# A change to a kernel

A Trainium2 kernel in raw Bass. Each change is traced through the code before it is run; then its result is given, and at the end why.

## The inputs

The reference program's inputs, by name, type and shape:

~~~text
x: float32 [3125, 128]
src: int32 [103125]
dst: int32 [103125]
edge_type_8: int32 [103125]
edge_weight: float32 [103125]
L0_gnn_V: float32 [4, 128, 128]
L0_gnn_w_comp: float32 [8, 4]
L0_gnn_loop_w: float32 [128, 128]
L0_gnn_bias: float32 [128]
L0_gnn_ffn_w: float32 [128, 128]
L0_gnn_ffn_b: float32 [128]
L0_gnn_ln_g: float32 [128]
L0_gnn_ln_b: float32 [128]
L1_gnn_Wq1: float32 [128, 128]
L1_gnn_bq1: float32 [128]
L1_gnn_Wk1: float32 [128, 128]
L1_gnn_bk1: float32 [128]
L1_gnn_Wv1: float32 [128, 128]
L1_gnn_bv1: float32 [128]
L1_gnn_Ws1: float32 [128, 128]
L1_gnn_bs1: float32 [128]
L1_gnn_Wq2: float32 [128, 128]
L1_gnn_bq2: float32 [128]
L1_gnn_Wk2: float32 [128, 128]
L1_gnn_bk2: float32 [128]
L1_gnn_Wv2: float32 [128, 128]
L1_gnn_bv2: float32 [128]
L1_gnn_Ws2: float32 [128, 128]
L1_gnn_bs2: float32 [128]
~~~

## The kernel

This version passes the check below. Parts that the changes do not touch are left out, as marked.

~~~python
from contextlib import ExitStack
import concourse.bass as bass
from concourse import mybir
F32 = mybir.dt.float32
BF16 = mybir.dt.bfloat16
I32 = mybir.dt.int32
U32 = mybir.dt.uint32
ALU = mybir.AluOpType
ACT = mybir.ActivationFunctionType
AX = mybir.AxisListType
NODES, EDGES, D = 3125, 103125, 128
RELS, BASES = 8, 4
HEADS, HD = 2, 64
T = 25
R = NODES // T
EC = EDGES // R
SLOTS = 64
COLS = 34
PAD = COLS * 128
BLOCKS = -(-EDGES // 128)
PAIRS = 63
CW = 500
CH = 7
FIRST = 5
NEG = -1.0e30
FLOOR = -1.0e29
MAGIC = 12582912.0
def widths():
    return [min(CW, NODES - CW * j) for j in range(CH)]
class Steps:
    def __init__(self, eng, sem, done=0):
        self.eng, self.sem, self.done = eng, sem, done
    def __call__(self, ins):
        ins.then_inc(self.sem, 1)
        self.done = self.done + 1
        self.eng.wait_ge(self.sem, self.done)
def is_int(t):
    return isinstance(t, int)
def inside(t):
    return not is_int(t) or 0 <= t < T
def half(t, par):
    if is_int(t):
        return t // 2
    return (t - par) // 2
def wait(eng, sem, value):
    if not is_int(value) or value > 0:
        eng.wait_ge(sem, value)
def build(nc, a, out):
    ctx = ExitStack()
    with ctx:
        ctx.enter_context(nc.allow_non_contiguous_dma(reason="small transposed rows"))
        def dram(name, shape, dt):
            return nc.dram_tensor(name, shape, dt, kind="Internal").ap()
# ... lines 54 to 62 left out
        with kept:
            def sb(name, shape, dt):
                return kept.enter_context(nc.sbuf_tensor(name, shape, dt))
# ... lines 66 to 68 left out
            m["ps"] = [kept.enter_context(nc.psum_tensor(f"ps{i}", [128, 512], F32)) for i in range(8)]
# ... lines 70 to 78 left out
            with ExitStack() as first:
                def sb1(name, shape, dt):
                    return first.enter_context(nc.sbuf_tensor(name, shape, dt))
# ... lines 82 to 99 left out
def prepare(nc, a, m):
    ctx = ExitStack()
    with ctx:
        def sb(name, shape, dt):
            return ctx.enter_context(nc.sbuf_tensor(name, shape, dt))
        def sem(name):
            return ctx.enter_context(nc.semaphore(name))
        ROWS = 4
        x, xT, eye, ones, ps = m["x"], m["xT"], m["eye"], m["ones"], m["ps"]
        V = sb("V", [128, BASES, D], F32)
        comp = sb("comp", [128, RELS * BASES], F32)
        W = sb("W", [128, RELS, D], F32)
# ... lines 112 to 140 left out
        def load_constants(sp):
            def load(to, src):
                sp.dma_start(to, src).then_inc(w_in, 16)
            load(m["loop_w"][:, 0:D], a["L0_gnn_loop_w"])
            load(m["loop_bias"][:, 0:D], a["L0_gnn_bias"].rearrange("(a n) -> a n", a=1))
# ... lines 146 to 158 left out
        W_IN = 16 * (5 + 2 * 10)
        @block.sync
        def _(sp):
            sp.dma_start(x[:, :, :], a["x"].rearrange("(t p) f -> p t f", p=R)).then_inc(x_in, 16)
            sp.dma_start(V[:, :, :], a["L0_gnn_V"].rearrange("b i o -> i b o")).then_inc(v_in, 16)
            sp.dma_start(comp[:, :], a["L0_gnn_w_comp"].rearrange("r b -> (r b)").partition_broadcast(128)).then_inc(v_in, 16)
            sp.dma_start(di[:, :], a["dst"].rearrange("(p n) -> p n", n=EC)).then_inc(e_in, 16)
            sp.dma_start(dn[0:R - 1, :], a["dst"].rearrange("(p n) -> p n", n=EC)[1:R, 0:SLOTS]).then_inc(e_in, 16)
            sp.dma_start(si[:, :], a["src"].rearrange("(p n) -> p n", n=EC)).then_inc(n_in, 16)
            sp.dma_start(ti[:, :], a["edge_type_8"].rearrange("(p n) -> p n", n=EC)).then_inc(n_in, 16)
            sp.dma_start(wf[:, :], a["edge_weight"].rearrange("(p n) -> p n", n=EC)).then_inc(n_in, 16)
# ... lines 170 to 220 left out
        def _(act):
            for n, (g, k) in enumerate(groups):
                act.wait_ge(xt_ps, n + 1)
                nc.scalar.copy(xT[:, g * R:(g + k) * R], ps[n % 2][:, 0:k * R]).then_inc(xt_ok, 1)
            for t in range(T):
                act.wait_ge(rel_ps, t + 1)
# ... lines 227 to 233 left out
            act.wait_ge(f_ps, 1)
            nc.scalar.copy(m["ffnT"][:, :], ps[3][:, 0:D]).then_inc(f_ok, 1)
        @block.vector
        def _(v):
            then = Steps(v, dve)
            V_ = nc.vector
# ... lines 240 to 262 left out
            then(V_.tensor_tensor(junk[:, :], df[:, 0:EC], df[:, SLOTS:EC + SLOTS], ALU.is_equal))
            V_.tensor_reduce(count[:, T + 3:T + 4], junk[:, :], AX.X, ALU.add).then_inc(cnt_ok, 1)
            v.wait_ge(n_in, 48)
            V_.tensor_copy(sf[:, :], si[:, :])
# ... lines 267 to 273 left out
            V_.tensor_copy(srcs[:, :, 1], cf[:, :])
            V_.scalar_tensor_tensor(srcs[:, :, 0], cf[:, :], -float(R), sf[:, :], ALU.mult, ALU.add).then_inc(src_ok, 1)
            v.wait_ge(cnt_ps, 1)
            V_.tensor_copy(m["starts"][:, :], ps[2][:, 0:T + 2])
# ... lines 278 to 285 left out
def message(nc, a, m):
    ctx = ExitStack()
    with ctx:
        def sb(name, shape, dt):
            return ctx.enter_context(nc.sbuf_tensor(name, shape, dt))
        def sem(name):
            return ctx.enter_context(nc.semaphore(name))
        x, xT, eye, ones, iota, starts, ps = (m[k] for k in ("x", "xT", "eye", "ones", "iota", "starts", "ps"))
        G = sb("gathered", [128, 2, COLS, D + 1], F32)
        A = sb("dst_onehot", [128, 2, COLS, R], F32)
        win = [sb(f"window{i}", [128, COLS * 3], F32) for i in range(2)]
        rel = [sb(f"rel_at{i}", [128, COLS], U32) for i in range(2)]
        ell = [sb(f"slots{i}", [128, SLOTS * 2], F32) for i in range(2)]
        eidx = [sb(f"slots_at{i}", [128, 1], U32) for i in range(2)]
        deg = [sb(f"degree{i}", [128, 1], F32) for i in range(2)]
        xt = [sb(f"xT_tile{i}", [128, R], F32) for i in range(2)]
        start = sb("tile_start", [128, 1], F32)
        nodes = sb("tile_nodes", [128, R], F32)
        tri = sb("tri", [128, 128], F32)
        loopw, lbias = m["loop_w"], m["loop_bias"]
        off = sb("unused", [128, SLOTS], F32)
        codes = sb("codes", [128, 2, 2, SLOTS], F32)
        codesT = sb("codesT", [128, 2, 64], BF16)
        iob = sb("iota_b", [128, 128], BF16)
        L = sb("low_onehot", [128, PAIRS, R], BF16)
        H = sb("high_onehot", [128, PAIRS, 2 * T], BF16)
        CT = sb("countsT", [R, T, 2 * PAIRS], F32)
        bias = [sb(f"bias{i}", [128, NODES], F32) for i in range(2)]
        lns = [sb(f"ln{i}", [R, CW], F32) for i in range(2)]
        tiny = sb("tiny", [128, 1], F32)
        spare = sb("spare", [128, 1], F32)
        psA, psS, psC, psT, psK = ps[0:2], ps[2], ps[3:5], ps[5:7], ps[7]
        const, dve, gps = sem("m_const"), sem("dve_m"), sem("pool_m")
        rel_ok, hot_ok, scaled = sem("rel_ok"), sem("hot_ok"), sem("scaled")
        win_in = [sem("win_in0"), sem("win_in1")]
        g_in = [[sem(f"g_in{i}_{part}") for part in range(2)] for i in range(2)]
        PARTS = (COLS // 2, COLS - COLS // 2)
        ell_in = [sem("ell_in0"), sem("ell_in1")]
        out_ok = [sem("bias_out0"), sem("bias_out1")]
        xt_ok, agg, deg_ok, st_ok, eidx_ok = sem("xt_ok_m"), sem("agg"), sem("deg_ok"), sem("st_ok"), sem("eidx_ok")
        codes_ok, codes_ps, lh_ok = sem("codes_ok"), sem("codes_ps"), sem("lh_ok")
        c_ps, c_ok, t_ps, ln_ok, masked, bias_ok = (sem("c_ps"), sem("c_ok"), sem("t_ps"), sem("ln_ok"), sem("masked"),
                                                    sem("bias_ok"))
        ROOTS_AFTER = 17
        SLOTS_AFTER = COLS - 3
        pairs = [min(10, PAIRS - 10 * j) for j in range(CH)]
        cw = widths()
        AFTER = 4
        gain, shift, ffnT, ffnb = m["ln_g"], m["ln_b"], m["ffnT"], m["ffn_b"]
        hrow = [sb(f"m_h_rows{i}", [R, D], F32) for i in range(2)]
        hT = sb("m_hT", [D, R], F32)
        ya = [sb(f"m_y_rows{i}", [R, D], F32) for i in range(2)]
# ... lines 338 to 349 left out
        def _(pool):
            settled = Steps(pool, gps, 1)
            def settle():
                pool.wait_ge(gps, settled.done)
                nc.gpsimd.tensor_tensor(spare[:, :], spare[:, :], spare[:, :], ALU.add).then_inc(gps, 1)
                settled.done = settled.done + 1
            nc.gpsimd.memset(spare[:, :], 0.0)
# ... lines 357 to 361 left out
            def slots(u, par):
                pool.wait_ge(eidx_ok, u + 1)
                if not is_int(u) or u >= 2:
                    pool.wait_ge(codes_ok, u - 1)
                settle()
                nc.gpsimd.indirect_dma_start(out=ell[par][:, :], out_offset=None, in_=m["sources"],
                                             in_offset=bass.IndirectOffsetOnAxis(ap=eidx[par][:, :], axis=0)).then_inc(ell_in[par], 16)
            def root(t, par):
                pool.wait_ge(asked, t - 2)
                nc.gpsimd.tensor_tensor(roots[1 - par][:, :], roots[1 - par][:, :], half_power[:, :], ALU.pow).then_inc(rooted, 1)
# ... lines 372 to 391 left out
        def _(sp):
            def window(t, par):
                at = sp.value_load(m["start_rows"][0:1, bass.ds(t, 1)], min_val=0, max_val=EDGES)
                if not is_int(t) or t >= 2:
                    sp.wait_ge(scaled, (t - 1) * 2)
                    sp.wait_ge(hot_ok, t - 1)
                sp.dma_start(win[par][:, :], m["records"][bass.ds(at, PAD), :].rearrange("(p n) c -> p (n c)", p=128)).then_inc(win_in[par], 16)
            window(0, 0)
            sp.wait_ge(const, 2)
            def step(t, par):
                v = t - 2
                if inside(t + 1):
                    window(t + 1, 1 - par)
                if inside(t - 4):
                    sp.wait_ge(x_ok, t - 3)
                    sp.dma_start(m["x1"][bass.ds((t - 4) * R, R), :], xnew[par][:, :]).then_inc(kept[par], 16)
                if inside(v):
                    sp.wait_ge(bias_ok, (v + 1) * CH)
                    sp.dma_start(m["bias"][bass.ds(v, 1), :, :].rearrange("a p n -> (a p) n"), bias[par][:, :]).then_inc(out_ok[par], 16)
            pipeline_loop(sp, step, AFTER)
            sp.wait_ge(out_ok[0], 16 * ((T + 1) // 2))
# ... lines 413 to 417 left out
        def _(v_):
            V = nc.vector
            V.memset(deg[0][:, :], 0.0)
            V.memset(deg[1][:, :], 0.0)
            V.memset(roots[0][:, :], 1.0)
            V.memset(roots[1][:, :], 1.0)
            V.memset(G[:, :, :, D:D + 1], 1.0)
            V.memset(loopw[:, D:D + 1], 0.0)
            V.memset(lbias[:, D:D + 1], 0.0)
            V.memset(tiny[:, :], 1.0e-37)
            V.tensor_copy(iob[:, :], iota[:, :])
            V.engine_nop().then_inc(const, 1)
            V.tensor_copy(nodes[:, :], iota[:, 0:R]).then_inc(dve, 1)
            v_.wait_ge(dve, 1)
            v_.wait_ge(const, 2)
            def rows_at(t, par):
                v_.wait_ge(win_in[par], (half(t, par) + 1) * 16)
                if not is_int(t) or t >= 2:
                    for part in range(2):
                        v_.wait_ge(g_in[par][part], half(t, par) * (16 * PARTS[part]))
                V.tensor_copy(rel[par][:, :], win[par].rearrange("p (j c) -> p j c", c=3)[:, :, 0]).then_inc(rel_ok, 1)
            def main(t, par, then):
                v_.wait_ge(win_in[par], (half(t, par) + 1) * 16)
                w3 = win[par].rearrange("p (j c) -> p j c", c=3)
                if not is_int(t) or t >= 2:
                    v_.wait_ge(agg, t - 1)
                V.tensor_tensor(A[:, par, :, :], nodes[:, :].unsqueeze(1).to_broadcast([128, COLS, R]),
                                w3[:, :, 1:2].to_broadcast([128, COLS, R]), ALU.is_equal).then_inc(hot_ok, 1)
                v_.wait_ge(hot_ok, t + 1)
                then(V.tensor_scalar_add(nodes[:, :], nodes[:, :], float(R)))
            def onehots(v, par, then):
                v_.wait_ge(ell_in[par], (half(v, par) + 1) * 16)
                wait(v_, codes_ok, v)
                then(V.tensor_scalar(off[:, :], iota[:, 0:SLOTS], deg[par][:, :], -512.0, ALU.is_ge, ALU.mult))
                slot = ell[par].rearrange("p (s c) -> p c s", c=2)
                for k in range(2):
                    last = V.tensor_tensor(codes[:, k, :, :], slot[:, k:k + 1, :].to_broadcast([128, 2, SLOTS]),
                                           off[:, :].unsqueeze(1).to_broadcast([128, 2, SLOTS]), ALU.add)
                then(last)
                V.tensor_scalar_add(codes[:, 1, 1, :], codes[:, 1, 1, :], float(T)).then_inc(codes_ok, 1)
                v_.wait_ge(codes_ps, v + 1)
                wait(v_, lh_ok, v)
                for q in range(2):
                    rows = slice(64 * q, 64 * (q + 1))
                    last = V.tensor_copy(codesT[rows, :, :], psK[rows, 0:256].rearrange("p (k q n) -> p k q n", k=2, q=2)[:, :, q, :])
                then(last)
                if not is_int(v) or v >= 1:
                    v_.wait_ge(c_ps, v * CH)
                V.tensor_tensor(L[:, :, :], iob[:, 0:R].unsqueeze(1).to_broadcast([128, PAIRS, R]),
                                codesT[:, 0, 0:PAIRS].unsqueeze(2).to_broadcast([128, PAIRS, R]), ALU.is_equal)
                V.tensor_tensor(H[:, :, :], iob[:, 0:2 * T].unsqueeze(1).to_broadcast([128, PAIRS, 2 * T]),
                                codesT[:, 1, 0:PAIRS].unsqueeze(2).to_broadcast([128, PAIRS, 2 * T]), ALU.is_equal).then_inc(lh_ok, 1)
            def sums(u, par, then):
                v_.wait_ge(agg, u + 1)
                if not is_int(u) or u >= 2:
                    v_.wait_ge(h_ps, u - 1)
                V.tensor_scalar_max(hrow[par][:, :], psA[par][0:R, 0:D], 0.0)
                wait(v_, eidx_ok, u)
                V.tensor_copy(start[:, :], starts[:, bass.ds(u, 1)])
                V.tensor_copy(deg[par][0:R, :], psA[par][0:R, D:D + 1]).then_inc(deg_ok, 1)
                v_.wait_ge(deg_ok, u + 1)
                v_.wait_ge(st_ok, u + 1)
                if not is_int(u) or u >= 2:
                    v_.wait_ge(ell_in[par], half(u, par) * 16)
                V.tensor_scalar(eidx[par][:, :], psS[:, 0:1], start[:, :], None, ALU.add).then_inc(eidx_ok, 1)
            def bias_rows(v, par, then):
                if not is_int(v) or v >= 2:
                    v_.wait_ge(out_ok[par], half(v, par) * 16)
                for j in range(CH):
                    n = v * CH + j
                    row = bias[par][0:R, CW * j:CW * j + cw[j]]
                    v_.wait_ge(ln_ok, n + 1)
                    V.tensor_scalar(row, psT[(par + j) % 2][0:R, 0:cw[j]], 0.0, NEG, ALU.is_equal, ALU.mult).then_inc(masked, 1)
                    v_.wait_ge(masked, n + 1)
                    V.tensor_tensor(row, row, lns[(par + j) % 2][:, 0:cw[j]], ALU.add).then_inc(bias_ok, 1)
            def moments(rows, which, par, to, eps, then):
                then(V.bn_stats(stats[which][:, :], rows))
                V.memset(spare2[:, :], 0.0).then_inc(then.sem, 1)
                then.done = then.done + 1
                then(V.bn_aggr(means[which][par][:, :], stats[which][:, :]))
                return V.tensor_scalar_add(to, means[which][par][:, 1:2], eps)
            def first(n, par, then):
                xs = x[:, bass.ds(n, 1), :].rearrange("p a f -> p (a f)")
                v_.wait_ge(y_ps, n + 1)
                V.tensor_tensor(ya[par][:, :], psK[0:R, 384:512], xs, ALU.add).then_inc(y_ok, 1)
                V.tensor_tensor(shifted[par][:, :], xs, shift[:, :], ALU.add)
                v_.wait_ge(y_ok, n + 1)
                return moments(ya[par][:, :], 0, par, roots[par][:, 0:1], 1.0e-8, then)
            def second(n, par, then):
                then(V.scalar_tensor_tensor(yb[par][:, :], ya[par][:, :], means[0][par][:, 0:1], gain[:, :], ALU.subtract, ALU.mult))
                then(V.scalar_tensor_tensor(yb[par][:, :], yb[par][:, :], roots[par][:, 0:1], shifted[par][:, :], ALU.mult, ALU.add))
                return moments(yb[par][:, :], 1, par, roots[1 - par][:, 1:2], 1.0e-5, then)
            def third(n, par):
                if not is_int(n) or n >= 2:
                    v_.wait_ge(x_ps, n - 1)
                    v_.wait_ge(kept[par], half(n, par) * 16)
                V.tensor_scalar(xnew[par][:, :], yb[par][:, :], means[1][par][:, 0:1], roots[1 - par][:, 1:2],
                                ALU.subtract, ALU.mult).then_inc(x_ok, 1)
            def step(t, par):
                count = Steps(v_, nrm, 5 * min(max(0, t - 3), T) + 3 * min(max(0, t - 2), T) if is_int(t) else 8 * t - 21)
# ... lines 518 to 528 left out
                if not is_int(t) or t >= 3:
                    v_.wait_ge(rooted, t - 2)
                if inside(t - 4):
                    third(t - 4, par)
# ... lines 533 to 544 left out
        def _(pe):
            pe.wait_ge(const, 2)
            def step(t, par):
# ... lines 548 to 554 left out
                            last = nc.tensor.matmul(psK[:, 128 * k + 64 * q:128 * k + 64 * (q + 1)],
                                                    codes[:, k].rearrange("p q s -> p (q s)"),
                                                    eye[:, PAIRS * q:PAIRS * q + 64], start=True, stop=True)
                    last.then_inc(codes_ps, 1)
                if inside(u):
                    pe.wait_ge(xt_ok, u + 1)
                    if not is_int(u) or u >= 2:
                        pe.wait_ge(deg_ok, u - 1)
                    acc = psA[1 - par][0:R, 0:D + 1]
                    nc.tensor.matmul(acc, xt[1 - par][:, :], loopw[:, :], start=True, stop=False)
                    nc.tensor.matmul(acc, ones[0:1, 0:R], lbias[:, :], start=False, stop=False)
                    pe.wait_ge(hot_ok, u + 1)
                    for j in range(COLS):
                        if j in (0, PARTS[0]):
                            pe.wait_ge(scaled, u * 2 + (1 if j == 0 else 2))
                        last = nc.tensor.matmul(acc, A[:, 1 - par, j, :], G[:, 1 - par, j, :], start=False, stop=(j == COLS - 1))
                    last.then_inc(agg, 1)
                    pe.wait_ge(deg_ok, u + 1)
                    if not is_int(t) or t >= 5:
                        pe.wait_ge(x_t_ok, t - 4)
                    nc.tensor.matmul(psS[:, 0:1], tri[:, :], deg[1 - par][:, :], start=True, stop=True).then_inc(st_ok, 1)
                if inside(v):
                    pe.wait_ge(lh_ok, v + 1)
                    for j in range(CH):
                        if not is_int(v) or v * CH + j >= 2:
                            pe.wait_ge(c_ok, v * CH + j - 1)
                        for i in range(pairs[j]):
                            p = 10 * j + i
                            last = nc.tensor.matmul(psC[(par + j) % 2][0:R, 2 * T * i:2 * T * (i + 1)], L[:, p, :], H[:, p, :],
                                                    start=True, stop=True)
                        last.then_inc(c_ps, 1)
                if inside(v):
                    nc.tensor.transpose(psK[:, 256:256 + R], hrow[par][:, :], eye[0:R, 0:R]).then_inc(h_ps, 1)
                    pe.wait_ge(c_ok, v * CH + CH)
                    for j in range(CH):
                        if not is_int(v) or v * CH + j >= 2:
                            pe.wait_ge(ln_ok, v * CH + j - 1)
                            pe.wait_ge(masked, v * CH + j - 1)
                        for i in range(cw[j] // R):
                            last = nc.tensor.transpose(psT[(par + j) % 2][0:R, R * i:R * (i + 1)], CT[:, 4 * j + i, 0:R], eye[0:R, 0:R])
                        last.then_inc(t_ps, 1)
                if inside(v):
                    pe.wait_ge(h_ok, v + 1)
                    nc.tensor.matmul(psK[0:R, 384:512], ones[0:1, 0:R], ffnb[:, :], start=True, stop=False)
                    nc.tensor.matmul(psK[0:R, 384:512], hT[:, :], ffnT[:, :], start=False, stop=True).then_inc(y_ps, 1)
                if inside(t - 4):
                    pe.wait_ge(eidx_ok, min(t, T) if is_int(t) else t)
                    if not is_int(t) or t >= 5:
                        pe.wait_ge(x_t_ok, t - 4)
                    pe.wait_ge(x_ok, t - 3)
                    nc.tensor.transpose(psS[:, 128:128 + R], xnew[par][:, :], eye[0:R, 0:R]).then_inc(x_ps, 1)
            pipeline_loop(pe, step, AFTER)
        @block.scalar
        def _(act):
            def step(t, par):
                v, u, up = t - 2, t - 1, 1 - par
                if inside(u):
                    if not is_int(u) or u >= 2:
                        act.wait_ge(agg, u - 1)
                    nc.scalar.copy(xt[up][:, :], xT[:, bass.ds(u * R, R)]).then_inc(xt_ok, 1)
                    for part in range(2):
                        act.wait_ge(g_in[up][part], (half(u, up) + 1) * (16 * PARTS[part]))
# ... lines 617 to 619 left out
                if inside(v):
                    if not is_int(v) or v >= 1:
                        act.wait_ge(t_ps, v * CH)
                    for j in range(CH):
                        act.wait_ge(c_ps, v * CH + j + 1)
                        k = pairs[j]
                        for q in range(2):
                            src = psC[(par + j) % 2][0:R, 0:2 * T * k].rearrange("p (i q c) -> p i q c", i=k, q=2)[:, :, q, :]
                            dst = CT[:, :, PAIRS * q + 10 * j:PAIRS * q + 10 * j + k].rearrange("p c i -> p i c")
                            last = nc.scalar.copy(dst, src)
                        last.then_inc(c_ok, 1)
                    act.wait_ge(h_ps, v + 1)
                    if not is_int(v) or v >= 1:
                        act.wait_ge(y_ps, v)
                    nc.scalar.copy(hT[:, :], psK[:, 256:256 + R]).then_inc(h_ok, 1)
                    for j in range(CH):
                        n = v * CH + j
                        act.wait_ge(t_ps, n + 1)
                        if not is_int(v) or n >= 2:
                            act.wait_ge(bias_ok, n - 1)
                        nc.scalar.activation(lns[(par + j) % 2][:, 0:cw[j]], psT[(par + j) % 2][0:R, 0:cw[j]], ACT.Ln,
                                             bias=tiny[0:R, :]).then_inc(ln_ok, 1)
                if inside(t - 4):
                    act.wait_ge(x_ps, t - 3)
                    nc.scalar.copy(xT[:, bass.ds((t - 4) * R, R)], psS[:, 128:128 + R]).then_inc(x_t_ok, 1)
            act.wait_ge(const, 2)
            pipeline_loop(act, step, AFTER)
def message_any(nc, a, m):
    ctx = ExitStack()
    with ctx:
        def sb(name, shape, dt):
            return ctx.enter_context(nc.sbuf_tensor(f"{name}_any", shape, dt))
        def sem(name):
            return ctx.enter_context(nc.semaphore(f"{name}_any"))
        h, xT, ones, iota, ps = (m[k] for k in ("h", "xT", "ones", "iota", "ps"))
# ... lines 655 to 659 left out
        G = sb("gathered", [128, D], F32)
        A = sb("dst_onehot", [128, R], F32)
        Ab = sb("dst_onehot_b", [128, R], BF16)
        B = sb("src_onehot", [128, NODES], BF16)
        every = sb("all_nodes", [128, NODES], F32)
        nodes = sb("tile_nodes", [128, R], F32)
# ... lines 666 to 668 left out
        lns = sb("ln", [R, NODES], F32)
        rows = sb("bias_rows", [128, NODES], F32)
        tiny = sb("tiny", [128, 1], F32)
# ... lines 672 to 674 left out
        cw = widths()
        SUMS = BLOCKS + 2
        CHAIN = 4 * BLOCKS + 3
        block = ctx.enter_context(nc.Block())
        @block.sync
        def _(sp):
# ... lines 681 to 687 left out
            with sp.Fori(0, T) as t:
                with sp.Fori(0, BLOCKS) as b:
                    sp.wait_ge(z["summed"], t * SUMS + b + 1)
                    sp.dma_start(G[:, :], m["messages"][bass.ds(b, 1), :, :].rearrange("a p f -> (a p) f")).then_inc(z["m_in"], 16)
                sp.wait_ge(z["dve"], 1 + (t + 1) * CHAIN)
                sp.dma_start(m["bias"][bass.ds(t, 1), :, :].rearrange("a p n -> (a p) n"), rows[:, :]).then_inc(z["bias_out"], 16)
            sp.wait_ge(z["bias_out"], 16 * (T + 1))
        @block.gpsimd
        def _(pool):
            nc.gpsimd.iota(every[:, :], pattern=[[1, NODES]], base=0, channel_multiplier=0,
                           allow_small_or_imprecise_dtypes=True).then_inc(z["iota_ok"], 1)
            nc.gpsimd.memset(spare[:, :], 0.0).then_inc(z["settled"], 1)
            with pool.Fori(0, BLOCKS) as b:
                pool.wait_ge(z["at_ok"], b + 1)
                pool.wait_ge(z["settled"], b + 1)
                nc.gpsimd.tensor_tensor(spare[:, :], spare[:, :], spare[:, :], ALU.add).then_inc(z["settled"], 1)
                nc.gpsimd.indirect_dma_start(out=G[:, :], out_offset=None, in_=m["rel_table"],
                                             in_offset=bass.IndirectOffsetOnAxis(ap=at[:, :], axis=0)).then_inc(z["g_in"], 16)
        @block.scalar
        def _(act):
            with act.Fori(0, T) as t:
                act.wait_ge(z["dve"], 1 + t * CHAIN)
                nc.scalar.copy(xt[:, :], xT[:, bass.ds(t * R, R)]).then_inc(z["xt_ok"], 1)
                act.wait_ge(z["summed"], (t + 1) * SUMS)
                for j in range(CH):
                    last = nc.scalar.activation(lns[:, CW * j:CW * j + cw[j]], ps[j][0:R, 0:cw[j]], ACT.Ln, bias=tiny[0:R, :])
                last.then_inc(z["ln_ok"], 1)
        @block.tensor
        def _(pe):
            pe.wait_ge(z["e_in"], 32)
            with pe.Fori(0, T) as t:
                pe.wait_ge(z["dve"], 1 + t * CHAIN)
                pe.wait_ge(z["xt_ok"], t + 1)
                nc.tensor.matmul(ps[CH][0:R, 0:D], xt[:, :], loopw[:, :], start=True, stop=False)
# ... lines 722 to 725 left out
                with pe.Fori(0, BLOCKS) as b:
                    pe.wait_ge(z["dve"], 1 + t * CHAIN + (b + 1) * 4)
                    nc.tensor.matmul(ps[CH][0:R, 0:D], A[:, :], G[:, :], start=False, stop=False)
                    for j in range(CH):
# ... lines 730 to 736 left out
        def _(v):
            V = nc.vector
# ... lines 739 to 743 left out
            v.wait_ge(z["iota_ok"], 1)
            V.scalar_tensor_tensor(srcs[:, :, 0], lohi[:, :, 1], float(R), lohi[:, :, 0], ALU.mult, ALU.add).then_inc(z["dve"], 1)
            v.wait_ge(z["dve"], 1)
            V.engine_nop().then_inc(z["bias_out"], 16)
            V.engine_nop().then_inc(z["stored"], 16)
# ... lines 749 to 751 left out
            with v.Fori(0, T) as t:
# ... lines 753 to 763 left out
                v.wait_ge(z["summed"], (t + 1) * SUMS)
                v.wait_ge(z["ln_ok"], t + 1)
                v.wait_ge(z["bias_out"], 16 * (t + 1))
                V.tensor_scalar_max(h[:, bass.ds(t, 1), :].rearrange("p a f -> p (a f)"), ps[CH][0:R, 0:D], 0.0)
# ... lines 768 to 772 left out
def pipeline_loop(eng, step, after=2):
    for t in range(FIRST):
        step(t, t % 2)
    with eng.Fori(0, (T - FIRST) // 2) as k:
        step(k * 2 + FIRST, FIRST % 2)
        step(k * 2 + FIRST + 1, (FIRST + 1) % 2)
    for t in range(T, T + after):
        step(t, t % 2)
def first_norms(nc, a, m):
    ctx = ExitStack()
    with ctx:
        def sb(name, shape, dt):
            return ctx.enter_context(nc.sbuf_tensor(name, shape, dt))
        def sem(name):
            return ctx.enter_context(nc.semaphore(name))
# ... lines 788 to 796 left out
        dve, h_ps, h_ok, y_ps, y_ok, x_ok, t_ps, t_ok, asked, rooted, half_ok, shift_ok, kept = (
            sem("f_" + n) for n in ("dve", "h_ps", "h_ok", "y_ps", "y_ok", "x_ok", "t_ps", "t_ok", "asked", "rooted",
                                    "half_ok", "shift_ok", "kept"))
        groups = [(g, min(4, T - g)) for g in range(0, T, 4)]
        N = len(groups)
# ... lines 802 to 805 left out
        def _(sp):
            for n, (g, k) in enumerate(groups):
                sp.wait_ge(x_ok, n + 1)
                sp.dma_start(m["x1"].rearrange("(t p) f -> p t f", p=R)[:, g:g + k, :], x[:, g:g + k, :]).then_inc(kept, 16)
            sp.wait_ge(kept, 16 * N)
        @block.gpsimd
        def _(pool):
            nc.gpsimd.memset(half_power[:, :, :], -0.5).then_inc(half_ok, 1)
            pool.wait_ge(half_ok, 1)
            for i, (which, n) in enumerate(powers):
                g, k = groups[n]
                if which == 0:
                    nc.gpsimd.tensor_tensor(shifted[:, g:g + k, :], x[:, g:g + k, :],
                                            shift[:, :].unsqueeze(1).to_broadcast([R, k, D]), ALU.add).then_inc(shift_ok, 1)
                pool.wait_ge(asked, i + 1)
                r = rstd[which][:, g:g + k, :]
                nc.gpsimd.tensor_tensor(r, r, half_power[:, 0:k, :], ALU.pow).then_inc(rooted, 1)
        @block.tensor
        def _(pe):
            def turn_h(n):
                g, k = groups[n]
                if n >= 2:
                    pe.wait_ge(h_ok, n - 1)
                for i in range(k):
                    last = nc.tensor.transpose(ps[n % 2][:, i * R:(i + 1) * R], h[:, g + i, :], eye[0:R, 0:R])
                last.then_inc(h_ps, 1)
            def turn_x(n):
                g, k = groups[n]
                pe.wait_ge(x_ok, n + 1)
                if n >= 2:
                    pe.wait_ge(t_ok, n - 1)
                for i in range(k):
                    last = nc.tensor.transpose(ps[4 + n % 2][:, i * R:(i + 1) * R], x[:, g + i, :], eye[0:R, 0:R])
                last.then_inc(t_ps, 1)
            turn_h(0)
            for n, (g, k) in enumerate(groups):
# ... lines 842 to 856 left out
        def _(act):
            def turn(n):
                g, k = groups[n]
                act.wait_ge(t_ps, n + 1)
                nc.scalar.copy(xT[:, g * R:(g + k) * R], ps[4 + n % 2][:, 0:k * R]).then_inc(t_ok, 1)
            for n, (g, k) in enumerate(groups):
# ... lines 863 to 871 left out
        def _(v):
            then = Steps(v, dve)
            V = nc.vector
            def moments(rows, which, n, eps):
                g, k = groups[n]
                for i in range(k):
                    last = V.bn_stats(stats[which][:, g + i, :], rows[:, g + i, :])
                then(last)
                for i in range(k):
                    last = V.bn_aggr(mean[which][:, g + i, :], stats[which][:, g + i, :])
                then(last)
                V.tensor_scalar_add(rstd[which][:, g:g + k, :], mean[which][:, g:g + k, 1:2], eps).then_inc(asked, 1)
# ... lines 884 to 906 left out
def conv(nc, a, m, layer, out):
    ctx = ExitStack()
    with ctx:
        def sb(name, shape, dt):
            return ctx.enter_context(nc.sbuf_tensor(f"{name}_l{layer}", shape, dt))
        def sem(name):
            return ctx.enter_context(nc.semaphore(f"{name}_l{layer}"))
        eye, ones, ps = m["eye"], m["ones"], m["ps"]
        inT = m["xT"] if layer == 1 else m["hT"]
        W = {c: m[f"W{c}{layer}"] for c in "qvs"}
# ... lines 917 to 925 left out
        SCALE = float(HD) ** -0.5
# ... lines 927 to 929 left out
        bias = [sb(f"bias_rows{i}", [128, NODES], F32) for i in range(2)]
        S = [sb(f"scores{i}", [R, HEADS, NODES], F32) for i in range(2)]
        PT = [sb(f"weightsT{i}", [R, CW], F32) for i in range(4)]
# ... lines 933 to 940 left out
        OT = [sb(f"sumsT{i}", [D, R], F32) for i in range(2)]
# ... lines 942 to 953 left out
        cw = widths()
        psS, psT, psO = ps[0:4], ps[4:6], ps[6:8]
        ON_V = (1, 5, 8, 11, 13)
        NT = HEADS * CH
        TURN = [((), ()), ((0,), (1,)), ((2,), (3,)), ((4,), (5,)), ((6,), (7, 8)), ((9,), (10, 11)), ((12,), (13,))]
        KU = CH * HEADS
        Q_STEPS = 6
        EXP_BEFORE = {3: 2, 5: 3}
        EXP_AT = 3
        on_v = [sum(c < i for c in ON_V) for i in range(NT + 1)]
        block = ctx.enter_context(nc.Block())
        def chunk_out(eng, u, i):
            if i in ON_V:
                wait(eng, z["pt"], u * len(ON_V) + (on_v[i] + 1))
            else:
                wait(eng, z["pa_ok"], u * (NT - len(ON_V)) + (i - on_v[i] + 1))
        @block.sync
        def _(sp):
            def step(t, par):
                if inside(t):
                    if not is_int(t) or t >= 2:
                        sp.wait_ge(z["masked"], (t - 1) * NT)
                    sp.dma_start(bias[par][:, :], m["bias"][bass.ds(t, 1), :, :].rearrange("a p n -> (a p) n")).then_inc(b_in[par], 16)
                if layer == 2 and inside(t - 1):
                    if not is_int(t) or t >= 3:
                        sp.wait_ge(z["asked"], t - 2)
                    sp.dma_start(x_old[1 - par][:, 0, :], m["x1"][bass.ds((t - 1) * R, R), :]).then_inc(x_in[1 - par], 16)
                if layer == 2 and inside(t - 3):
                    sp.wait_ge(z["rows_ok"], t - 2)
                    sp.dma_start(out[bass.ds((t - 3) * R, R), :], rows[1 - par][:, 0, :]).then_inc(out_ok[1 - par], 16)
# ... lines 984 to 992 left out
            def split_q(t):
                pq = Steps(pool, z["pool"], t * Q_STEPS)
                if not is_int(t) or t >= 1:
                    pool.wait_ge(z["pool"], t * Q_STEPS)
                    pool.wait_ge(z["q_laid"], t)
                nc.gpsimd.tensor_tensor(spare3[:, :], half_power[:, 0, :], half_power[:, 0, :], ALU.mult).then_inc(z["pool"], 1)
                pq.done = pq.done + 1
                pq(nc.gpsimd.tensor_copy(q_now[:, :], qT[:, bass.ds(t * R, R)]))
                pq(nc.gpsimd.tensor_tensor(qhi[:, 0, :], q_now[:, :], ones[:, 0:R], ALU.mult))
                pq(nc.gpsimd.tensor_tensor(qrest[:, :], q_now[:, :], qhi[:, 0, :], ALU.subtract))
                pq(nc.gpsimd.tensor_tensor(qsmall[:, 0, :], qrest[:, :], ones[:, 0:R], ALU.mult))
                nc.gpsimd.tensor_tensor(qsmall[:, 1, :], qrest[:, :], qsmall[:, 0, :], ALU.subtract).then_inc(z["pool"], 1)
            split_q(0)
            def step(t, par):
                if inside(t + 1):
                    split_q(t + 1)
                if inside(t - 2):
                    if not is_int(t) or t >= 4:
                        pool.wait_ge(z["o_ps"], t - 3)
                    nc.gpsimd.tensor_copy(x_now[par][:, :], inT[:, bass.ds((t - 2) * R, R)]).then_inc(z["x_cur"], 1)
                if layer == 2 and inside(t - 2):
                    pool.wait_ge(z["asked"], t - 1)
                    nc.gpsimd.tensor_tensor(rstd[:, :, :], rstd[:, :, :], half_power[:, :, :], ALU.pow).then_inc(z["rooted"], 1)
# ... lines 1016 to 1038 left out
            def product(u, up, c):
                for hd in range(HEADS):
                    chunk_out(pe, u, HEADS * c + hd)
                for b in range(cw[c] // R):
                    for hd in range(HEADS):
                        last = nc.tensor.matmul(psO[up][HD * hd:HD * (hd + 1), 0:R], vals[:, 4 * c + b, hd, :],
                                                PT[(2 * up + HEADS * c + hd) % 4][:, b * R:(b + 1) * R],
                                                start=(c == 0 and b == 0), stop=(c == CH - 1 and b == 0))
                last.then_inc(z["pv_ok"], 1)
            def scores(t, par, j, hd):
                if j == 0 and hd == 0:
                    pe.wait_ge(z["q_laid"], t + 1)
                if not is_int(t) or t * CH + j >= 2:
                    pe.wait_ge(z["masked"], (t * CH + (j - 2)) * 2 + (hd + 1))
                for i, (q, k) in enumerate(((0, 0), (0, 1), (1, 2))):
                    last = nc.tensor.matmul(psS[2 * ((par + j) % 2) + hd][0:R, 0:cw[j]], qparts[par][:, hd, q, :],
                                            kparts[:, hd, k, CW * j:CW * j + cw[j]], start=(i == 0), stop=(i == 2))
                last.then_inc(z["qk"], 1)
# ... lines 1057 to 1094 left out
            def k_mid(n):
                j, hd = n // 2, n % 2
                act.wait_ge(z["krest_ok"], n + 1)
                nc.scalar.copy(kparts[:, hd, 1, CW * j:CW * j + cw[j]], krest[n % 2][:, 0:cw[j]]).then_inc(z["kmid_ok"], 1)
# ... lines 1099 to 1114 left out
            def lay_q(t, par):
                act.wait_ge(z["pool"], (t + 1) * Q_STEPS)
                if not is_int(t) or t >= 2:
                    act.wait_ge(z["qk"], (t - 1) * NT)
                for hd in range(HEADS):
                    own, other = slice(HD * hd, HD * (hd + 1)), slice(HD * (1 - hd), HD * (2 - hd))
                    nc.scalar.copy(qparts[par][own, hd, :, :], qhi[own, :, :].to_broadcast([HD, 2, R]))
                    last = nc.scalar.copy(qparts[par][other, hd, :, :], qsmall[own, :, :])
                last.then_inc(z["q_laid"], 1)
            def sums_out(w, par):
                act.wait_ge(z["pv_ok"], (w + 1) * CH)
                if not is_int(w) or w >= 2:
                    act.wait_ge(z["o_ps"], w - 1)
                nc.scalar.copy(OT[par][:, :], psO[par][:, 0:R]).then_inc(z["ot_ok"], 1)
            def step(t, par):
                u, up, w = t - 1, 1 - par, t - 2
                def exps(n):
                    hd, (lo, hi) = n % 2, ((0, CW * EXP_AT), (CW * EXP_AT, NODES))[n // 2]
                    part = S[up][:, hd, lo:hi]
                    nc.scalar.activation(part, part, ACT.Exp, bias=neg[up][:, hd:hd + 1],
                                         accum_out=sums[up][:, hd, n // 2:n // 2 + 1]).then_inc(z["exp_ok"], 1)
# ... lines 1136 to 1163 left out
            def turned(w, par):
                act.wait_ge(z["r_ps"], w + 1)
                nc.scalar.copy(m["hT"][:, bass.ds(w * R, R)], psO[par][:, 128:128 + R]).then_inc(z["r_ok"], 1)
# ... lines 1167 to 1169 left out
        def _(v):
            V = nc.vector
            V.memset(qT[:, NODES:NODES + R], 0.0)
            V.tensor_scalar_mul(bq_scaled[:, :], bq[:, :], SCALE).then_inc(z["bq_ok"], 1)
            def k_low(n):
                j, hd = n // 2, n % 2
                own, other = slice(HD * hd, HD * (hd + 1)), slice(HD * (1 - hd), HD * (2 - hd))
                at = slice(CW * j, CW * j + cw[j])
                V.tensor_copy(kparts[other, hd, 2, at], kparts[other, hd, 0, at])
                v.wait_ge(z["kmid_ok"], n + 1)
                V.tensor_tensor(kparts[own, hd, 2, at], krest[n % 2][own, 0:cw[j]], kparts[own, hd, 1, at], ALU.subtract).then_inc(z["k_ok"], 1)
# ... lines 1181 to 1190 left out
            def finish(w, par, then):
                v.wait_ge(z["exp_ok"], (w + 1) * 4)
                v.wait_ge(z["o_ps"], w + 1)
                O = psO[par][0:R, 256:384].rearrange("p (h f) -> p h f", h=HEADS)
# ... lines 1195 to 1215 left out
            def normalize(w, par):
                v.wait_ge(z["rooted"], w + 1)
                r = rows[par][:, 0, :]
                V.tensor_scalar(r, r, mean[:, 0, 0:1], rstd[:, 0, :], ALU.subtract, ALU.mult).then_inc(z["rows_ok"], 1)
            CHAIN = 2 if layer == 1 else 6
# ... lines 1221 to 1259 left out
INPUTS = ['x', 'src', 'dst', 'edge_type_8', 'edge_weight', 'L0_gnn_V', 'L0_gnn_w_comp', 'L0_gnn_loop_w', 'L0_gnn_bias',
          'L0_gnn_ffn_w', 'L0_gnn_ffn_b', 'L0_gnn_ln_g', 'L0_gnn_ln_b'] + [
              f'L1_gnn_{w}{k}{l}' for l in (1, 2) for k in 'qkvs' for w in 'Wb']
def kernel(**inputs):
# ... lines 1264 to 1268 left out
    for name in INPUTS:
        value = np.ascontiguousarray(inputs[name])
        arrays[f"in_{name}"] = value
        args[name] = nc.dram_tensor(f"in_{name}", value.shape, mybir.dt.from_np(value.dtype), kind="ExternalInput").ap()
    out = nc.dram_tensor("out", (NODES, D), F32, kind="ExternalOutput").ap()
# ... lines 1274 to 1276 left out
~~~

## The check

Each version is built for the chip and then run in the instruction-level simulator with its race detector on. The run must end, and the outputs must be finite and agree with the reference within bounds. A version can fail by a data race, a semaphore race, a deadlock, NaN or inf, wrong values, a read of memory that it has not written, or a refusal by the build. The simulator fills memory that was never written with NaN and refuses most reads of bytes that still belong to an earlier tile. The race detector takes semaphore waits and drains, with what follows from them, as order. Queue order serves between TensorE's matmuls and transposes, except in the row-tile case below; on another engine it does not order a compute instruction's write after an earlier compute instruction's read, whatever the distance. It also counts as data races, when nothing orders them, two engines on one PSUM bank and 32-partition quadrant, reads included; two matmuls from different row tiles of one tiling mode into one bank and quadrant; and two Pool instructions in which different Q7 cores both read or both write the same 16 partitions, the cores being counted from each operand's start partition. A wait on an engine's compute instruction covers its earlier compute instructions. Most reads of SBUF or PSUM bytes last written under another tensor's name are refused, padding included.

## Change 1, to the kernel above

~~~diff
--- before.py
+++ after.py
@@ -22,6 +22,7 @@
 CW = 500
 CH = 7
 FIRST = 5
+STEEP = 2.0e30
 NEG = -1.0e30
 FLOOR = -1.0e29
 MAGIC = 12582912.0
@@ -300,21 +301,22 @@
         deg = [sb(f"degree{i}", [128, 1], F32) for i in range(2)]
         xt = [sb(f"xT_tile{i}", [128, R], F32) for i in range(2)]
         start = sb("tile_start", [128, 1], F32)
-        nodes = sb("tile_nodes", [128, R], F32)
         tri = sb("tri", [128, 128], F32)
         loopw, lbias = m["loop_w"], m["loop_bias"]
         off = sb("unused", [128, SLOTS], F32)
         codes = sb("codes", [128, 2, 2, SLOTS], F32)
-        codesT = sb("codesT", [128, 2, 64], BF16)
         iob = sb("iota_b", [128, 128], BF16)
         L = sb("low_onehot", [128, PAIRS, R], BF16)
         H = sb("high_onehot", [128, PAIRS, 2 * T], BF16)
         CT = sb("countsT", [R, T, 2 * PAIRS], F32)
         bias = [sb(f"bias{i}", [128, NODES], F32) for i in range(2)]
         lns = [sb(f"ln{i}", [R, CW], F32) for i in range(2)]
-        tiny = sb("tiny", [128, 1], F32)
+        low = sb("minus_half_count", [128, 1], F32)
+        back = sb("half_count", [128, 1], F32)
         spare = sb("spare", [128, 1], F32)
         psA, psS, psC, psT, psK = ps[0:2], ps[2], ps[3:5], ps[5:7], ps[7]
+        nodes = [psA[i][:, 256:256 + R] for i in range(2)]
+        codesT = psS[:, 256:384].rearrange("p (k n) -> p k n", k=2)
         const, dve, gps = sem("m_const"), sem("dve_m"), sem("pool_m")
         rel_ok, hot_ok, scaled = sem("rel_ok"), sem("hot_ok"), sem("scaled")
         win_in = [sem("win_in0"), sem("win_in1")]
@@ -324,8 +326,7 @@
         out_ok = [sem("bias_out0"), sem("bias_out1")]
         xt_ok, agg, deg_ok, st_ok, eidx_ok = sem("xt_ok_m"), sem("agg"), sem("deg_ok"), sem("st_ok"), sem("eidx_ok")
         codes_ok, codes_ps, lh_ok = sem("codes_ok"), sem("codes_ps"), sem("lh_ok")
-        c_ps, c_ok, t_ps, ln_ok, masked, bias_ok = (sem("c_ps"), sem("c_ok"), sem("t_ps"), sem("ln_ok"), sem("masked"),
-                                                    sem("bias_ok"))
+        c_ps, c_ok, t_ps, ln_ok, bias_ok = sem("c_ps"), sem("c_ok"), sem("t_ps"), sem("ln_ok"), sem("bias_ok")
         ROOTS_AFTER = 17
         SLOTS_AFTER = COLS - 3
         pairs = [min(10, PAIRS - 10 * j) for j in range(CH)]
@@ -424,10 +425,12 @@
             V.memset(G[:, :, :, D:D + 1], 1.0)
             V.memset(loopw[:, D:D + 1], 0.0)
             V.memset(lbias[:, D:D + 1], 0.0)
-            V.memset(tiny[:, :], 1.0e-37)
+            V.memset(low[:, :], -0.5)
+            V.memset(back[:, :], 0.5000001)
             V.tensor_copy(iob[:, :], iota[:, :])
+            V.tensor_scalar_add(nodes[1], iota[:, 0:R], float(R))
             V.engine_nop().then_inc(const, 1)
-            V.tensor_copy(nodes[:, :], iota[:, 0:R]).then_inc(dve, 1)
+            V.tensor_copy(nodes[0], iota[:, 0:R]).then_inc(dve, 1)
             v_.wait_ge(dve, 1)
             v_.wait_ge(const, 2)
             def rows_at(t, par):
@@ -441,10 +444,9 @@
                 w3 = win[par].rearrange("p (j c) -> p j c", c=3)
                 if not is_int(t) or t >= 2:
                     v_.wait_ge(agg, t - 1)
-                V.tensor_tensor(A[:, par, :, :], nodes[:, :].unsqueeze(1).to_broadcast([128, COLS, R]),
-                                w3[:, :, 1:2].to_broadcast([128, COLS, R]), ALU.is_equal).then_inc(hot_ok, 1)
-                v_.wait_ge(hot_ok, t + 1)
-                then(V.tensor_scalar_add(nodes[:, :], nodes[:, :], float(R)))
+                then(V.tensor_tensor(A[:, par, :, :], nodes[par].unsqueeze(1).to_broadcast([128, COLS, R]),
+                                     w3[:, :, 1:2].to_broadcast([128, COLS, R]), ALU.is_equal))
+                V.tensor_scalar_add(nodes[par], nodes[par], float(2 * R)).then_inc(hot_ok, 1)
             def onehots(v, par, then):
                 v_.wait_ge(ell_in[par], (half(v, par) + 1) * 16)
                 wait(v_, codes_ok, v)
@@ -487,9 +489,8 @@
                     n = v * CH + j
                     row = bias[par][0:R, CW * j:CW * j + cw[j]]
                     v_.wait_ge(ln_ok, n + 1)
-                    V.tensor_scalar(row, psT[(par + j) % 2][0:R, 0:cw[j]], 0.0, NEG, ALU.is_equal, ALU.mult).then_inc(masked, 1)
-                    v_.wait_ge(masked, n + 1)
-                    V.tensor_tensor(row, row, lns[(par + j) % 2][:, 0:cw[j]], ALU.add).then_inc(bias_ok, 1)
+                    V.scalar_tensor_tensor(row, psT[(par + j) % 2][0:R, 0:cw[j]], STEEP, lns[(par + j) % 2][:, 0:cw[j]],
+                                           ALU.mult, ALU.min).then_inc(bias_ok, 1)
             def moments(rows, which, par, to, eps, then):
                 then(V.bn_stats(stats[which][:, :], rows))
                 V.memset(spare2[:, :], 0.0).then_inc(then.sem, 1)
@@ -561,9 +562,9 @@
                     if not is_int(u) or u >= 2:
                         pe.wait_ge(deg_ok, u - 1)
                     acc = psA[1 - par][0:R, 0:D + 1]
+                    pe.wait_ge(hot_ok, u + 1)
                     nc.tensor.matmul(acc, xt[1 - par][:, :], loopw[:, :], start=True, stop=False)
                     nc.tensor.matmul(acc, ones[0:1, 0:R], lbias[:, :], start=False, stop=False)
-                    pe.wait_ge(hot_ok, u + 1)
                     for j in range(COLS):
                         if j in (0, PARTS[0]):
                             pe.wait_ge(scaled, u * 2 + (1 if j == 0 else 2))
@@ -588,8 +589,7 @@
                     pe.wait_ge(c_ok, v * CH + CH)
                     for j in range(CH):
                         if not is_int(v) or v * CH + j >= 2:
-                            pe.wait_ge(ln_ok, v * CH + j - 1)
-                            pe.wait_ge(masked, v * CH + j - 1)
+                            pe.wait_ge(bias_ok, v * CH + j - 1)
                         for i in range(cw[j] // R):
                             last = nc.tensor.transpose(psT[(par + j) % 2][0:R, R * i:R * (i + 1)], CT[:, 4 * j + i, 0:R], eye[0:R, 0:R])
                         last.then_inc(t_ps, 1)
@@ -626,7 +626,7 @@
                         for q in range(2):
                             src = psC[(par + j) % 2][0:R, 0:2 * T * k].rearrange("p (i q c) -> p i q c", i=k, q=2)[:, :, q, :]
                             dst = CT[:, :, PAIRS * q + 10 * j:PAIRS * q + 10 * j + k].rearrange("p c i -> p i c")
-                            last = nc.scalar.copy(dst, src)
+                            last = nc.scalar.activation(dst, src, ACT.Identity, bias=low[0:R, :])
                         last.then_inc(c_ok, 1)
                     act.wait_ge(h_ps, v + 1)
                     if not is_int(v) or v >= 1:
@@ -638,7 +638,7 @@
                         if not is_int(v) or n >= 2:
                             act.wait_ge(bias_ok, n - 1)
                         nc.scalar.activation(lns[(par + j) % 2][:, 0:cw[j]], psT[(par + j) % 2][0:R, 0:cw[j]], ACT.Ln,
-                                             bias=tiny[0:R, :]).then_inc(ln_ok, 1)
+                                             bias=back[0:R, :]).then_inc(ln_ok, 1)
                 if inside(t - 4):
                     act.wait_ge(x_ps, t - 3)
                     nc.scalar.copy(xT[:, bass.ds((t - 4) * R, R)], psS[:, 128:128 + R]).then_inc(x_t_ok, 1)
~~~

### Trace

1. Diff, in order.
 - `STEEP` is added.
 - SBUF `nodes`, `codesT` and `tiny` go. `low` and `back` come. `nodes[i]` becomes `psA[i][:, 256:381]` (banks ps0/ps1), and `codesT` becomes `psS[:, 256:384]` (bank ps2), fp32.
 - Semaphore `masked` goes.
 - Set-up writes `low`, `back` and both `nodes`.
 - `main` uses `nodes[par]`, steps by 2R, and moves the `hot_ok` increment to the add.
 - `bias_rows` becomes one `scalar_tensor_tensor`.
 - PE's `hot_ok` wait moves before the first `acc` matmul; the `psT` reuse waits become `bias_ok`.
 - The ACT count copy gains bias -0.5; Ln takes `back`.

2. Values. `CT` holds count - 0.5, and the transpose keeps it. For count 0, Ln sees about 1.2e-7 and gives about -16, while -0.5 * 2e30 = -1e30, so `min` gives -1e30. For count 1, 0.5 * 2e30 = 1e30 and `min` gives ln(1.0000001), about 0. For count 3, it gives ln 3. These match the old mask and logarithm closely and are finite.

3. Operands. `scalar_tensor_tensor` has one PSUM input (`psT`) and one SBUF input (`lns`). `A` is made from PSUM `nodes` and SBUF `w3`. L and H read SBUF `iob` and PSUM `codesT`. The Trainium skill's PSUM page allows one PSUM tensor input to VectorE and 4-byte writes; each case keeps to that. The column ranges fit: acc 0:129 and nodes 256:381; psS 0:1, 128:253 and 256:384. `start=True` clears bits and not data, so neighbouring columns survive.

4. `low` and `back` are written before `V.engine_nop().then_inc(const, 1)`, and ACT begins with `act.wait_ge(const, 2)`. Both names are written before use.

5. `nodes` on one engine. `main(0)` reads columns 0..124 and adds 250. `main(1)` uses `nodes[1]`, written before `dve` 1, which Vector waited on. At t = 2 Vector waits `agg` 1; PE reached that after `hot_ok` 1, which is on the add of `main(0)`. At t = 24 it waits `agg` 23, behind `hot_ok` 23. The read-then-write inside `main` is separated by `then`, still one counted step. The removed `hot_ok` self-wait is replaced.

6. Does `nodes` collide with PE on ps0/ps1? In step t PE fills `psA[1 - par]` for u = t-1, now only after `hot_ok` u+1, so `main(u)` is over. `main(t)` touches `psA[par]` after `agg` t-1, so tile t-2 is complete. For t = 5, tile 3 is complete and PE works in the other bank. The moved wait closes this bank.

7. `psT` and `lns`. The transpose of chunk n waits `bias_ok` n-1. That increment's instruction follows `ln_ok` n-1, so both readers of the bank are done. ACT's rewrite of `lns` waits `bias_ok` n-1. Nothing else printed waited on `masked`.

8. `codesT` shares bank ps2 with four other accesses: PE matmul `psS[:, 0:1]`, the Vector read of it in `sums`, PE transpose into `psS[:, 128:253]`, and the ACT copy out of it. First the two PE writes. The x transpose of step t comes after `pe.wait_ge(lh_ok, v + 1)`, which covers the L and H reads, and after `eidx_ok`. For the `psS[:, 0:1]` matmul the place of `onehots` matters. PE issues the codes matmuls before `acc`, and they read `codes`, so they need `onehots(v)` to have run. `sums(u)` waits `agg` u+1, which lies after them. Thus `onehots(v)` must precede `sums(u)` in Vector's step, and PE's `deg_ok` u+1 wait covers it.

9. Does anything hold Vector's new write of `codesT` behind ACT's copy out of ps2? Take step 4: PE transposes `xnew` of tile 0 and raises `x_ps` to 1; ACT, last in its step, runs `nc.scalar.copy(xT..., psS[:, 128:128 + R]).then_inc(x_t_ok, 1)`. Step 5 on Vector: `onehots(3)` waits `ell_in`, `codes_ok` 3, `codes_ps` 4 and `lh_ok` 3, then copies into `psS[rows, 256:384]`. `codes_ps` 4 comes from PE at the start of step 5. That proves PE's tile 0 transpose is complete and says nothing of ACT's copy.

10. Routes through other semaphores. PE's `pe.wait_ge(x_t_ok, t - 4)` (value 1 at t = 5) stands before the `psS[:, 0:1]` matmul, after the codes matmuls, so it does not order step 5's `codes_ps`. `ln_ok` 21 from step 4's bias rows precedes ACT's copy. `agg` 4, needed by `main(5)`, was raised by PE in step 4, also before it. `win_in` for tile 5 follows `scaled` 8, the tile 3 part of ACT's step 4, again before the copy. `ell_in` depends on Pool and `eidx_ok`. `x_ps` reaches Vector from PE only.

11. One route stays open: if Vector ran `rows_at(t + 1)` before `onehots(t - 2)`, the window's `scaled` wait could reach ACT's step t, past the copy. The callers are in left-out parts of `step`, as are PE's waits ahead of the codes matmuls. No printed line shows such an edge. The middle trip t = 14 has the same shape: ACT's copy of tile 9 against `onehots(12)`. At t = 26, the last `onehots` (tile 24) meets the copy of tile 21.

12. Does the column distance help? ACT reads 128:253 on all four quadrants, and Vector writes 256:384 on all four, in the same bank. The Trainium skill's PSUM page says such a pair collides even at disjoint columns. With `codesT` in SBUF the pair did not exist.

13. Weighing. Arithmetic, operands, the `nodes` banks and the `masked` removal close. The fault met first is the unordered pair in bank ps2: ACT's x copy of step t-1 and Vector's `codesT` copy of step t, first possible in step 5. The forecast is a data race report, with the unseen order inside `step` as the doubt.

Verdict before the run: it fails with a data race (chance of passing: 27 in 100).

### Result

The version failed with a data race.

~~~text
PsumBankConflict: PSUM bank conflict (core 0): DVE WRITE(ps2) and the earlier Activation READ(ps2) both use PSUM bank 2, partitions 0-31, and nothing orders them: the earlier instruction is Activation instruction #265 and engine DVE is only synchronized with Activation instructions through #264.
Prior Instruction I-4589 : ACT TensorCopy wait:S[m_x_ps]>=1 out=[dt.float32@xT_set:[[3125, 128], [1, 125]]] in=[dt.float32@ps2_set+128:[[512, 128], [1, 125]]]  update:S[m_x_t_ok]++1
Current Instruction I-2715 : DVE TensorCopy wait:S[lh_ok]>=R[DVE_tmp_2694] out=[dt.float32@ps2_set+256:[[512, 64], [1, 128]]] in=[dt.float32@ps7_set:[[512, 64], [128, 2], [1, 64]]] 
~~~

## Trying a fix

Step 9 found this. I-4589 is ACT's `xT` copy from `ps2_set+128`; I-2715 is Vector's first `codesT` copy, into `ps2_set+256`. ACT #265 lies one past the #264 Vector has covered. `onehots(v)` must await `x_t_ok` `v - 2`, the previous step's copy.

~~~diff
--- before.py
+++ after.py
@@ -460,4 +460,5 @@
                 v_.wait_ge(codes_ps, v + 1)
                 wait(v_, lh_ok, v)
+                wait(v_, x_t_ok, v - 2)
                 for q in range(2):
                     rows = slice(64 * q, 64 * (q + 1))
~~~

At step t, v is t - 2 and ACT's copy in step t - 1 raises `x_t_ok` to t - 4, exactly `v - 2`. ACT's next copy follows PE's `lh_ok` wait, so both sides close. The awaited copy needs only step t - 1 work, so no cycle shows. ACT alone is seen raising the count. A second fault in the moved `nodes` banks or in left-out lines remains the main risk, judged small. Chance of passing: 84 in 100.

The patched version passed the check.

The run confirms that the wait on `x_t_ok` closes the reported pair in ps2; the patched version was not run on a chip. It cures the fault: Vector's write now follows ACT's read. The change stays whole. Given up is any overlap of Vector's `codesT` copies, and the L and H work behind them, with ACT's copy. `codesT` kept in SBUF would also cure it, at the cost of that part of the change.

## Why change 1 failed

The rule comes from the check: two engines on one PSUM bank and quadrant need an order, even at disjoint columns. Before the change `codesT` was in SBUF, and Vector's read of `psS[:, 0:1]` stood behind PE's `x_t_ok` wait and `st_ok`.

A chip would be harmed if the two overlap: the Trainium skill's PSUM page measures ScalarE read against VectorE write as a `PSUM_COLLISION`, with status 1004 and mostly wrong data read. Not run here.

The trace in hindsight. The forecast was right, and steps 9 and 10 decided it. Recounted, they hold, as do the later pairs in step 11. Step 11 left open whether the unseen caller order in `step` supplied an edge through `rows_at`; the message settles that it did not. The place of PE's codes matmuls ahead of `acc`, used in steps 8 and 9, is printed, but the waits ahead of them are left out; the message settles that they supplied no edge for the reported pair either. The patched version keeps `nodes` in `psA`, the new arithmetic and the removal of `masked`, which agrees with the closures in steps 2 to 7.

To carry over. When a scratch buffer moves from SBUF into a PSUM bank, list every other engine's access to that bank and quadrant, whatever the columns. For each such access, paired with each new write and each new read of the buffer, find the order between the two, in one direction or the other, made by waits or drains and what follows from them. Where a new access comes after another engine's read, the order must rest on that read itself, not merely on the PE write that fed it.
